# A change to a kernel

A Trainium2 kernel in Tile for eight cores. Each change is traced through the code before it is run; then its result is given, and at the end why.

## The reference

~~~python
import numpy as np
import jax
import jax.numpy as jnp
def _softmax(x, axis=-1):
    return jax.nn.softmax(x, axis=axis)
def _gelu(x):
    return jax.nn.gelu(x, approximate=True)
def _silu(x):
    return jax.nn.silu(x)
def _sigmoid(x):
    return jax.nn.sigmoid(x)
def _layernorm(x, axis=-1, eps=1e-5):
    m = jnp.mean(x, axis=axis, keepdims=True)
    v = jnp.var(x, axis=axis, keepdims=True)
    return (x - m) / jnp.sqrt(v + eps)
def _scatter_add(tgt, idx, src, axis=0):
    return tgt.at[idx].add(src)
def _segment_sum(src, seg, n):
    return jax.ops.segment_sum(src, seg, n)
kernel_name = 'mk_adj_preln_d1_adj_512_4799a3'
def setup_float32(seed: int = 0):
    np.random.seed(seed)
    _w = jnp.asarray
    def _rec_inputs():
        import jax
        import jax.numpy as jnp
        _gk = jax.random.key(0)
        x = -0.0002928 + 1 * jax.random.normal(jax.random.fold_in(_gk, 1), (8192, 512), jnp.float32)
        _a = jax.random.bernoulli(jax.random.fold_in(_gk, 2), 0.000488281, (8192, 8192))
        _a = jnp.logical_or(_a, jnp.swapaxes(_a, -1, -2))
        _a = jnp.logical_or(_a, jnp.eye(8192, dtype=bool))
        _af = _a.astype(jnp.float32)
        _af = _af * jax.random.uniform(jax.random.fold_in(_gk, 3), (8192, 8192), jnp.float32, 0.05, 5.41998)
        adj = _af
        return x, adj
    x, adj = _rec_inputs()
    def _L0_gnn_setup():
        import jax, jax.numpy as jnp
        import numpy as np
        N = 8192
        D = 512
        EPS = 1e-12
        key = jax.random.key(0)
        k1, k2 = jax.random.split(key)
        cur = jax.random.normal(k1, (N, D), dtype=jnp.float32)
        incidence_m = jax.random.normal(k2, (N, N), dtype=jnp.float32)
        return {'cur': cur, 'incidence_m': incidence_m}
    _L0_gnn_all = _L0_gnn_setup()
    _L0_gnn_in = {k: v for k, v in _L0_gnn_all.items() if k in ()}
    del _L0_gnn_all
    return {
        "x": x,
        "adj": adj,
    }
def reference_float32(x, adj):
    import jax
    import jax.numpy as jnp
    def _L0_gnn_ref(cur, incidence_m):
        import jax, jax.numpy as jnp
        import numpy as np
        N = 8192
        D = 512
        EPS = 1e-12
        mask = incidence_m > 0
        head = jax.lax.stop_gradient(mask.astype(incidence_m.dtype))
        head = head / jnp.maximum(jnp.sqrt(jnp.sum(head * head, axis=-1, keepdims=True)), EPS)
        inc = incidence_m + head
        edge_fea = inc @ cur
        edge_degree = jnp.sum(inc, axis=-1, keepdims=True)
        return edge_fea / edge_degree
    h = jnp.maximum(_layernorm(x, axis=-1), 0.0)
    x = x + _L0_gnn_ref(h, adj)
    return x
_drawn_inputs = setup_float32
def setup_float32(seed=0):
    import zlib
    import numpy as np
    out = dict(_drawn_inputs(seed))
    spreads = {}
    factors = {}
    for name, (base, spread) in spreads.items():
        noise = np.random.default_rng([zlib.crc32(name.encode()), seed]).standard_normal(out[name].shape)
        drawn = base * np.exp(spread * noise) if base else spread * noise
        out[name] = jnp.asarray(drawn.astype(out[name].dtype))
    for name, factor in factors.items():
        out[name] = (out[name] * factor).astype(out[name].dtype)
    return out
def setup_inputs():
    return {k: jnp.asarray(v).astype(jnp.bfloat16) for k, v in setup_float32(0).items()}
def reference(**inputs):
    out = reference_float32(**{k: v.astype(jnp.float32) for k, v in inputs.items()})
    return jax.tree.map(lambda v: v.astype(jnp.bfloat16), out)
~~~

## The kernel

This version passes the check below.

~~~python
import concourse.bass as bass
from concourse import mybir
AF = mybir.ActivationFunctionType
ALU = mybir.AluOpType
BF = mybir.dt.bfloat16
F16 = mybir.dt.float16
F32 = mybir.dt.float32
U32 = mybir.dt.uint32
ET = mybir.EngineType
GROUPS = [list(range(8))]
NB = 8
def input_shard_spec():
    return {
        "x": (("core_a", "core_b", "hbm"), None),
        "adj": (("core_a", "core_b", "hbm"), None),
    }
def kernel(tc, ins, outs):
    nc = tc.nc
    x, adj, out = ins["x"], ins["adj"], outs[0]
    adj_v = adj[:, :].rearrange("(i m c e) (r q f) -> m e q c i r f", i=4, m=4, c=32, e=2, r=8, q=4)
    out_v = out[:, :].rearrange("(r i m c e) d -> m e i c r d", r=8, i=4, m=4, c=32, e=2)
    x_v = x[:, :].rearrange("(i m c e) d -> m i c e d", i=4, m=4, c=32, e=2)
    with (
        tc.sbuf_pool(name="one", bufs=1) as one,
        tc.sbuf_pool(name="work", bufs=2) as wk,
        tc.psum_pool(name="ps", bufs=4) as pp,
    ):
        nc.scalar.preload_act_table_set("sqrt_and_others")
        xs = one.tile([128, 8, 512], BF, name="xs")
        A, S, SQ, RP, DEG, AT, PS = {}, {}, {}, {}, {}, {}, {}
        tiny = one.tile([128, 1], F32, name="tiny")
        nc.vector.memset(tiny[:], -1.1754944e-38)
        epsc = one.tile([128, 1], F32, name="epsc")
        nc.vector.memset(epsc[:], 1e-5)
        half = one.tile([128, 1], F32, name="half")
        nc.vector.memset(half[:], 4096.0)
        Bq = one.tile([128, 128], BF, name="Bq")
        nc.gpsimd.memset(Bq[:], 1.0)
        for q in range(4):
            v = Bq[32 * q:32 * q + 32, :].rearrange("p (b i) -> p b i", b=4)
            nc.gpsimd.affine_select(out=v, in_=v, compare_op=ALU.is_equal, fill=0.0, base=0,
                                    pattern=[[0, 4], [-1, 32]], channel_multiplier=1)
        sel = one.tile([128, 2, 4], F32, name="sel")
        nc.vector.memset(sel[:], 0.0)
        for q in range(4):
            nc.vector.memset(sel[32 * q:32 * q + 32, :, q:q + 1], 1.0)
        Ht = [one.tile([128, 8, 512], BF, name=f"H{t}") for t in range(8)]
        def load(b, eng):
            if b not in A:
                A[b] = wk.tile([128, 4, 8, 256], BF, name="a", bufs=3)
            for i in range(4):
                for q in range(4):
                    eng.dma_start(out=A[b][32 * q:32 * q + 32, i], in_=adj_v[b // 2, b % 2, q, :, i])
        def flat(b, i):
            return A[b][:, i].rearrange("p r f -> p (r f)")
        def junk():
            return wk.tile([128, 2048], BF, name="junk", bufs=1)
        def sign(b, i, cnt):
            nc.scalar.activation(junk()[:], flat(b, i), AF.Sign, bias=tiny[:], accum_out=cnt[:, i:i + 1])
        def dve_count(b, i, cnt):
            j = wk.tile([128, 2048], BF, name="hd", bufs=3)
            nc.vector.tensor_scalar(out=j[:], in0=flat(b, i), scalar1=0.0, scalar2=0.0, op0=ALU.is_gt, op1=ALU.add,
                                    accum_out=cnt[:, i:i + 1])
            nc.vector.tensor_scalar(out=cnt[:, i:i + 1], in0=cnt[:, i:i + 1], scalar1=2.0, scalar2=-2048.0,
                                    op0=ALU.mult, op1=ALU.add)
        def count_mm(b, ch, i0=0, i1=4):
            pc = pp.tile([128, 4], F32, name="pc", bufs=2)
            nc.tensor.matmul(pc[:, i0:i1], Bq[:], ch[:, i0:i1], start=True, stop=True)
            if i0 == 0:
                SQ[b] = wk.tile([128, 4], F32, name="sq", bufs=3)
            nc.scalar.activation(SQ[b][:, i0:i1], pc[:, i0:i1], AF.Sqrt, bias=half[:], scale=0.5)
        def recip_s(b, i0=0, i1=4):
            if i0 == 0:
                S[b] = wk.tile([128, 4], F32, name="s", bufs=3)
            nc.vector.tensor_scalar(out=S[b][:, i0:i1], in0=SQ[b][:, i0:i1], scalar1=1e-12, scalar2=None, op0=ALU.max)
            nc.vector.reciprocal(S[b][:, i0:i1], S[b][:, i0:i1])
        def asum(b, i):
            if i == 0:
                RP[b] = wk.tile([128, 4], F32, name="rp", bufs=3)
            nc.scalar.activation(junk()[:], flat(b, i), AF.Copy, accum_out=RP[b][:, i:i + 1])
        HD = {}
        def p_head(b, m, i0=0, i1=4):
            if (b, m) not in HD:
                HD[b, m] = wk.tile([128, 4, 8, 64], BF, name="hd", bufs=3)
            for i in range(i0, i1):
                nc.vector.tensor_scalar(out=HD[b, m][:, i], in0=A[b][:, i, :, 64 * m:64 * m + 64], scalar1=0.0,
                                        scalar2=S[b][:, i:i + 1], op0=ALU.is_gt, op1=ALU.mult)
        def p_add(b, m, i0=0, i1=4):
            hd = HD[b, m][:, i0:i1]
            nc.vector.tensor_tensor(out=hd, in0=A[b][:, i0:i1, :, 64 * m:64 * m + 64], in1=hd, op=ALU.add)
        def p_tr(b, m, i0=0, i1=4):
            if (b, m) not in AT:
                AT[b, m] = wk.tile([128, 8, 128], U32, name="AT", bufs=9)
            nc.vector.transpose(out=AT[b, m][:].rearrange("p r (i c) -> p i r c", i=4)[:, i0:i1],
                                in_=HD[b, m][:, i0:i1].bitcast(U32))
        def mm(b, m, e, r, d0=0, d1=512):
            if b == 0:
                ps = PS.setdefault((0, 0), None) or pp.tile([128, 512], F32, name="ps", bufs=4)
                PS[0, 0] = ps
                ps = ps[:, d0:d1]
            else:
                if (b, d0) not in PS:
                    PS[b, d0] = pp.tile([128, 512], F32, name="ps", bufs=4)
                ps = PS[b, d0][:, :d1 - d0]
            w = AT[b, m][:, r, :].bitcast(BF).rearrange("p (i e) -> p i e", e=2)
            nc.tensor.matmul(ps, w[:, :, e], Ht[2 * m + e][:, r, d0:d1],
                             start=(m + e + r == 0 and (b > 0 or d0 == 0)), stop=(m == 3 and e == 1 and r == 7))
        def deg_prep(b):
            hl2 = wk.tile([128, 2, 4], BF, name="hl2")
            nc.vector.tensor_copy(out=hl2[:, 0, :], in_=RP[b][:])
            nc.vector.tensor_tensor(out=hl2[:, 1, :], in0=RP[b][:], in1=hl2[:, 0, :], op=ALU.subtract)
            return hl2
        def deg_mm(b, hl2):
            pd = pp.tile([128, 8], F32, name="pd", bufs=2)
            nc.tensor.matmul(pd[:], Bq[:], hl2[:].rearrange("p a b -> p (a b)"), start=True, stop=True)
            return pd[:].rearrange("p (a b) -> p a b", a=2)
        def deg_fin(b, pd):
            dj = wk.tile([128, 2, 4], F32, name="dj")
            d1 = wk.tile([128, 1], F32, name="d1")
            deg = wk.tile([128, 1], F32, name="deg")
            nc.vector.tensor_tensor_reduce(out=dj[:, 0, :], in0=SQ[b][:], in1=sel[:, 0, :],
                                           scale=1.0, scalar=0.0, op0=ALU.mult, op1=ALU.add, accum_out=d1[:])
            nc.vector.tensor_tensor_reduce(out=dj[:], in0=pd, in1=sel[:],
                                           scale=1.0, scalar=d1[:], op0=ALU.mult, op1=ALU.add, accum_out=deg[:])
            nc.vector.reciprocal(deg[:], deg[:])
            DEG[b] = deg
        def fin(b, d0=0, d1=512):
            n = d1 - d0
            o = wk.tile([128, n], BF, name=f"o{n}")
            nc.vector.scalar_tensor_tensor(out=o[:], in0=PS[b, d0][:, :n], scalar=DEG[b][:], in1=xs[:, b, d0:d1],
                                           op0=ALU.mult, op1=ALU.add)
            recv = wk.tile([128, 8, n], BF, name="recv")
            with tc.collective(replica_groups=GROUPS, sems=1, shared_outs=[recv[:]]) as cc:
                inc = cc.remote_dma_broadcast_einops(recv[:], o[:], remote_sem=cc.sems[0],
                                                     repeat="R p f -> S p R f")
                cc.wait_inc(cc.sems[0], inc, acquire=[recv[:]])
            eng = nc.sync if b >= 6 else nc.gpsimd
            for i in range(4):
                eng.dma_start(out=out_v[b // 2, b % 2, i][:, :, d0:d1], in_=recv[32 * i:32 * i + 32])
        with tc.manual_schedule(engines={ET.PE, ET.DVE, ET.Activation, ET.SP}):
            for m in range(0, 4, 2):
                for i in range(4):
                    nc.sync.dma_start(
                        out=xs[32 * i:32 * i + 32, 2 * m:2 * m + 4, :].rearrange("c (m e) d -> c m (e d)", m=2),
                        in_=x_v[m:m + 2, i].rearrange("m c e d -> c m (e d)"))
            load(0, nc.sync)
            load(1, nc.sync)
            st = one.tile([128, 8, 6], F32, name="st")
            mv = one.tile([128, 8, 2], F32, name="mv")
            rstd = one.tile([128, 8], F32, name="rstd")
            nmr = one.tile([128, 8], F32, name="nmr")
            A[2] = wk.tile([128, 4, 8, 256], BF, name="a", bufs=3)
            a2 = A[2][:].rearrange("p i r f -> p (i r f)")
            hx = wk.tile([128, 6, 512], BF, name="recv")
            hl = ([hx[:, 0, :]] + [a2[:, 4096 * t + 1792:4096 * t + 2304] for t in range(2)]
                  + [hx[:, t, :] for t in range(1, 6)])
            ev = []
            def at(t, f, *args):
                ev.append((t, len(ev), f, args))
            def run():
                for _, _, f, args in sorted(ev, key=lambda v: v[:2]):
                    f(*args)
                ev.clear()
            CNT, HL2 = {}, {}
            def warm(n):
                PS[1, 0] = pp.tile([128, 512], F32, name="ps", bufs=4)
                for _ in range(n):
                    nc.tensor.matmul(PS[1, 0][:], Bq[:], xs[:, 0, :], start=True, stop=True)
            def do_sign(b, i, on_dve=False):
                if i == 0:
                    CNT[b] = wk.tile([128, 4], F16, name="cnt", bufs=3)
                with nc.allow_low_precision(reason="a count up to 2048 is exact in fp16"):
                    (dve_count if on_dve else sign)(b, i, CNT[b])
            def do_cmm(b, i0=0, i1=4):
                count_mm(b, CNT.pop(b), i0, i1)
            def do_deg_prep(b):
                HL2[b] = deg_prep(b)
            def do_deg(b):
                deg_fin(b, deg_mm(b, HL2.pop(b)))
            def piece(t, b, m):
                at(t, p_head, b, m)
                at(t + 2.2, p_add, b, m)
                at(t + 4.6, p_tr, b, m)
            def piece_now(t, b, m):
                at(t, p_head, b, m)
                at(t + 0.001, p_add, b, m)
                at(t + 0.002, p_tr, b, m)
            for t in range(8):
                nc.vector.bn_stats(out=st[:, t, :], in_=xs[:, t, :])
            for t in range(8):
                nc.vector.bn_aggr(out=mv[:, t, :], in_=st[:, t, :])
            do_sign(0, 0)
            nc.scalar.activation(rstd[:], mv[:, :, 1], AF.Sqrt, bias=epsc[:])
            do_sign(0, 1, True)
            nc.vector.reciprocal(rstd[:], rstd[:])
            nc.vector.scalar_tensor_tensor(out=nmr[:], in0=mv[:, :, 0], scalar=-1.0, in1=rstd[:],
                                           op0=ALU.mult, op1=ALU.mult)
            for t in range(2):
                nc.vector.tensor_scalar(out=hl[t], in0=xs[:, t, :], scalar1=mv[:, t, 0:1],
                                        scalar2=rstd[:, t:t + 1], op0=ALU.subtract, op1=ALU.mult)
            with tc.collective(replica_groups=GROUPS, sems=10, shared_outs=[h[:] for h in Ht]) as cc:
                used = []
                def bcast(t, d0, d1):
                    sem = cc.sems[len(used)]
                    used.append(sem)
                    dst = Ht[t][:, :, d0:d1]
                    inc = cc.remote_dma_broadcast_einops(dst, hl[t][:, d0:d1], remote_sem=sem,
                                                         repeat="R p f -> S p R f")
                    cc.wait_inc(sem, inc, acquire=[dst])
                def send(t):
                    if t < 2:
                        nc.vector.tensor_scalar(out=hl[t], in0=hl[t], scalar1=0.0, scalar2=None, op0=ALU.max)
                        bcast(t, 0, 256)
                        bcast(t, 256, 512)
                    else:
                        nc.scalar.activation(hl[t], xs[:, t, :], AF.Relu, bias=nmr[:, t:t + 1],
                                             scale=rstd[:, t:t + 1])
                        bcast(t, 0, 512)
                at(19, do_sign, 0, 2)
                at(20.5, do_sign, 0, 3, True)
                at(21.4, do_cmm, 0)
                at(21.7, warm, 18)
                at(22.2, recip_s, 0)
                for i in range(3):
                    at((21.9, 24, 26)[i], do_sign, 1, i)
                at(22.3, p_head, 0, 0)
                at(23.4, p_add, 0, 0)
                at(24.5, send, 0)
                at(24.6, send, 1)
                at(25, p_tr, 0, 0)
                at(26.6, do_sign, 1, 3, True)
                at(27.8, p_head, 0, 1)
                at(27.9, do_cmm, 1)
                at(28.7, recip_s, 1)
                at(29.1, p_head, 1, 0)
                at(29.4, p_add, 1, 0)
                at(29.5, p_tr, 1, 0)
                at(29.6, p_add, 0, 1)
                at(29.7, p_tr, 0, 1)
                for t in range(2, 8):
                    at(29.2, send, t)
                run()
            at(32, load, 2, nc.sync)
            for k, (m, b) in enumerate(((1, 1), (2, 0), (2, 1), (3, 0), (3, 1))):
                piece_now(35 + 3.6 * k, b, m)
            def mms(t, b, m, e):
                for r in range(8):
                    at(t + 0.263 * r, mm, b, m, e, r)
            for m in range(4):
                for b in range(2):
                    for e in range(2):
                        if m + b == 0:
                            for d0 in (0, 256):
                                for r in range(8):
                                    at(29 + 2.1 * e + d0 / 256 + 0.1 * r, mm, b, m, e, r, d0, d0 + 256)
                        else:
                            mms(29.8 + 8.4 * m + 4.2 * b + 2.1 * e, b, m, e)
            for i in range(4):
                at(34 + 2 * i, asum, 0, i)
                at(42 + 2 * i, asum, 1, i)
                at((46.5, 48.4, 50.3, 51.5)[i], do_sign, 2, i, i == 3)
                at(58.5 + 2 * i, do_sign, 3, i)
            at(50, load, 3, nc.sync)
            at(54.7, do_cmm, 2)
            at(55.4, recip_s, 2)
            for b in range(2):
                at(48 + b, do_deg_prep, b)
                at(56.5 + 0.3 * b, do_deg, b)
            LAST = ((0, 384), (384, 512))
            def T(b):
                return 64.2 + 16.8 * (b - 2)
            for b in range(2, NB):
                for m in range(4):
                    piece({2: 55.5 + 3.6 * m, 3: T(b) - 9.5 + 4 * m}.get(b, T(b) - 12 + 4.2 * m), b, m)
                    for e in range(2):
                        if b < NB - 1:
                            mms(T(b) + 4.2 * m + 2.1 * e, b, m, e)
                        else:
                            for d0, d1 in LAST:
                                for r in range(8):
                                    at(T(b) + 16.8 * d0 / 512 + (d1 - d0) / 512 * (4.2 * m + 2.1 * e + 0.26 * r),
                                       mm, b, m, e, r, d0, d1)
                for i in range(4):
                    at((T(b) + (4 if b == 2 else 0.8) if b < NB - 1 else T(b) - 8) + 2 * i, asum, b, i)
                    if b >= 4:
                        at(T(b) - 26 + 2 * i, do_sign, b, i)
                if b >= 3:
                    z = 0.4 if b == 3 else 0
                    at(T(b) - 13.6 + z, do_cmm, b)
                    at(T(b) - 12.4 + z, recip_s, b)
                if b >= 4:
                    at(T(b) - 45, load, b, nc.sync)
                at(T(b) + (15.8 if b < NB - 1 else 2), do_deg_prep, b)
                at(T(b) + (19.5 if b < NB - 1 else 5.5), do_deg, b)
            for b in range(NB - 1):
                at(T(b + 1) + 3 if b > 1 else 64.3 + 4 * b, fin, b)
            for d0, d1 in LAST:
                at(T(NB - 1) + 16.8 * d1 / 512 + 0.2, fin, NB - 1, d0, d1)
            run()
~~~

## The check

Each version is built for the chip and then run in the instruction-level simulator with its race detector on. The run must end, and the outputs must be finite and agree with the reference within bounds. A version can fail by a data race, a semaphore race, a deadlock, NaN or inf, wrong values, a read of memory that it has not written, or a refusal by the build. The simulator fills memory that was never written with NaN and refuses most reads of bytes that still belong to an earlier tile. Tile gives a tile its slot at its first write; tiles of one tag take their slots in the order in which the code first writes them, while other ready work may be reordered; a deadlock over slots is found when the kernel is built.

## Change 1, to the kernel above

~~~diff
--- before.py
+++ after.py
@@ -1,3 +1,4 @@
+import itertools
 import concourse.bass as bass
 from concourse import mybir
 AF = mybir.ActivationFunctionType
@@ -154,13 +155,14 @@
             hx = wk.tile([128, 6, 512], BF, name="recv")
             hl = ([hx[:, 0, :]] + [a2[:, 4096 * t + 1792:4096 * t + 2304] for t in range(2)]
                   + [hx[:, t, :] for t in range(1, 6)])
-            ev = []
+            ev, seq = [], itertools.count()
             def at(t, f, *args):
-                ev.append((t, len(ev), f, args))
-            def run():
-                for _, _, f, args in sorted(ev, key=lambda v: v[:2]):
+                ev.append((t, next(seq), f, args))
+            def run(until=1e9):
+                todo = sorted((v for v in ev if v[0] < until), key=lambda v: v[:2])
+                ev[:] = [v for v in ev if v[0] >= until]
+                for _, _, f, args in todo:
                     f(*args)
-                ev.clear()
             CNT, HL2 = {}, {}
             def warm(n):
                 PS[1, 0] = pp.tile([128, 512], F32, name="ps", bufs=4)
@@ -198,6 +200,20 @@
             for t in range(2):
                 nc.vector.tensor_scalar(out=hl[t], in0=xs[:, t, :], scalar1=mv[:, t, 0:1],
                                         scalar2=rstd[:, t:t + 1], op0=ALU.subtract, op1=ALU.mult)
+            for k, (m, b) in enumerate(((1, 1), (2, 0), (2, 1), (3, 0), (3, 1))):
+                piece_now(35 + 3.6 * k, b, m)
+            def mms(t, b, m, e):
+                for r in range(8):
+                    at(t + 0.263 * r, mm, b, m, e, r)
+            for m in range(4):
+                for b in range(2):
+                    for e in range(2):
+                        if m + b == 0:
+                            for d0 in (0, 256):
+                                for r in range(8):
+                                    at(29 + 2.1 * e + d0 / 256 + 0.1 * r, mm, b, m, e, r, d0, d0 + 256)
+                        else:
+                            mms(29.8 + 8.4 * m + 4.2 * b + 2.1 * e, b, m, e)
             with tc.collective(replica_groups=GROUPS, sems=10, shared_outs=[h[:] for h in Ht]) as cc:
                 used = []
                 def bcast(t, d0, d1):
@@ -237,41 +253,30 @@
                 at(29.5, p_tr, 1, 0)
                 at(29.6, p_add, 0, 1)
                 at(29.7, p_tr, 0, 1)
-                for t in range(2, 8):
+                for t in range(2, 6):
                     at(29.2, send, t)
-                run()
-            at(32, load, 2, nc.sync)
-            for k, (m, b) in enumerate(((1, 1), (2, 0), (2, 1), (3, 0), (3, 1))):
-                piece_now(35 + 3.6 * k, b, m)
-            def mms(t, b, m, e):
-                for r in range(8):
-                    at(t + 0.263 * r, mm, b, m, e, r)
-            for m in range(4):
-                for b in range(2):
-                    for e in range(2):
-                        if m + b == 0:
-                            for d0 in (0, 256):
-                                for r in range(8):
-                                    at(29 + 2.1 * e + d0 / 256 + 0.1 * r, mm, b, m, e, r, d0, d0 + 256)
-                        else:
-                            mms(29.8 + 8.4 * m + 4.2 * b + 2.1 * e, b, m, e)
+                for i in range(4):
+                    at(34 + 2 * i, asum, 0, i)
+                at(43, send, 6)
+                at(43.1, send, 7)
+                at(36.5, load, 2, nc.sync)
+                run(43.15)
             for i in range(4):
-                at(34 + 2 * i, asum, 0, i)
-                at(42 + 2 * i, asum, 1, i)
-                at((46.5, 48.4, 50.3, 51.5)[i], do_sign, 2, i, i == 3)
+                at(43.2 + 2 * i, asum, 1, i)
+                at((51.2, 53.1, 55, 52.7)[i], do_sign, 2, i, i == 3)
                 at(58.5 + 2 * i, do_sign, 3, i)
             at(50, load, 3, nc.sync)
-            at(54.7, do_cmm, 2)
-            at(55.4, recip_s, 2)
+            at(57.2, do_cmm, 2)
+            at(57.9, recip_s, 2)
             for b in range(2):
-                at(48 + b, do_deg_prep, b)
+                at(51 + b, do_deg_prep, b)
                 at(56.5 + 0.3 * b, do_deg, b)
             LAST = ((0, 384), (384, 512))
             def T(b):
                 return 64.2 + 16.8 * (b - 2)
             for b in range(2, NB):
                 for m in range(4):
-                    piece({2: 55.5 + 3.6 * m, 3: T(b) - 9.5 + 4 * m}.get(b, T(b) - 12 + 4.2 * m), b, m)
+                    piece({2: 58 + 3.6 * m, 3: T(b) - 9.5 + 4 * m}.get(b, T(b) - 12 + 4.2 * m), b, m)
                     for e in range(2):
                         if b < NB - 1:
                             mms(T(b) + 4.2 * m + 2.1 * e, b, m, e)
~~~

### Trace

1. The diff, in order.
 - `import itertools`; `seq` replaces `len(ev)`; `run(until)` runs only events below `until` and keeps the rest.
 - The five `piece_now` entries and the `mm` events of blocks 0 and 1 are registered before the collective (tags "hd", "AT", "ps"; tiles `Ht`).
 - Inside the collective: sends 2 to 5 stay at 29.2, sends 6 and 7 go to 43 and 43.1, `asum(0, i)` moves in, load 2 goes to 36.5, and `run(43.15)` replaces `run()`.
 - After it: `asum(1, i)`, `do_sign(2, i)`, `do_cmm(2)`, `recip_s(2)`, `do_deg_prep` and the pieces of block 2 get later times.

2. Event list. Is an event lost or run twice? `todo` takes `v[0] < until` and `ev[:]` keeps `v[0] >= until`: a clean partition. `next(seq)` stays unique after the partial run, so `v[:2]` never ties. The final `run()` has `until=1e9`, and the last time is near 165. Nothing is lost.

3. What now runs inside the collective on PE. Block 0, m=0 starts at 29.0. Block 1, m=0 is at 34.0 and 36.1; block 0, m=1 at 38.2 and 40.3. Block 1, m=1, e=0 starts at 42.4, so r=0,1,2 (42.926) fall inside and r=3 (43.189) outside. These read `Ht[0]` to `Ht[3]` only. Sends 0 and 1 are at 24.5 and 24.6, and sends 2 and 3 at 29.2. Each `bcast` ends in `cc.wait_inc(sem, inc, acquire=[dst])`, issued in program order ahead of the matmul that reads that `dst`. The first reader of `Ht[2]` is at 38.2, after the acquire at 29.2. Who writes the bytes before the read: the remote broadcasts, with the acquire naming exactly that slice. For sends 0 and 1 the two halves 0:256 and 256:512 are acquired separately, and block 0's m=0 reads match those halves. Block 1 reads all 512 columns after both acquires.

4. Matmul operands. `AT[0,0]` is written at 25, `AT[1,0]` at 29.5, `AT[0,1]` at 29.7, `AT[1,1]` at 35.002, `AT[0,2]` at 38.602. Their first uses are 29.0, 34.0, 38.2, 42.4 and 46.6. `AT[1,2]` at 42.202 precedes 50.8; `AT[0,3]` at 45.802 precedes 55; `AT[1,3]` at 49.402 precedes 59.2. No key is missing and every writer comes first.

5. PSUM. `warm` at 21.7 creates `PS[1,0]`; block 1 reuses it and its first matmul has start=True. Block 0 starts at d0=0, e=0, r=0 only; d0=256 begins at 30.0 with start False. The Trainium skill's PSUM page states that a first matmul clears the bits of the whole bank, so the d0=256 half overwrites on its first pass. Both groups then accumulate across the collective's exit, which names no PSUM. Closed.

6. Semaphores of the collective. Two sends with two broadcasts make 4, and six sends with one make 6: ten of `sems=10`. The index comes from `len(used)`, so no semaphore is shared. Splitting the sends in time changes no count.

7. Can moving sends 6 and 7 close a cycle? ACT ahead of them holds Relu 2 to 5 and `asum(0, 0..3)` at 34, 36, 38, 40. The `asum` calls read `A[0]`, loaded at the start, and write `junk`, used by ACT alone. ACT's Sqrt from `count_mm(1)` needs the PE matmul at 27.9, which is ahead of every `Ht` matmul. So Relu 6 waits on nothing that needs `Ht[6]` from a peer. PE's readers of `Ht[6]` are m=3, at 55 and later. Each core runs the same order, so the peers' sends come as well. No cycle appears.

8. Load 2 is the sharper question. `hl[1] = a2[1792:2304]` and `hl[2] = a2[5888:6400]` lie inside `A[2]`, and they are the sources of broadcasts 1 and 2. Load 2 formerly stood after the collective's exit; now it stands inside at 36.5. Can it overwrite a source still being read? In program order both broadcasts (24.6 and 29.2) come first. The first range straddles i=0 and i=1 of `A[2]` (boundary 2048), the second i=2 and i=3 (boundary 6144). So all sixteen load DMAs have a tile-level overlap in bytes with a source: all 32-partition slices of i=0..3 meet `hl[1]` or `hl[2]`. The broadcast takes `hl[t][:, d0:d1]` as an operand, so the write-after-read edge is one that Tile records and waits on. The receive count alone would not show that the local read ended; how the broadcast reports its local completion is not printed. The exit formerly stood between as well. This stays a residual risk, not a shown fault.

9. Does load 2 stall anything else? SP's next work is load 3 at 50, and it waits on DMA reads only. The slot of `A[2]` was taken at its first write through `hl[1]`, so no new slot is asked for.

10. Tag "a", three slots. Load 3 at 50 needs `A[0]`: last readers are `asum(0,3)` at 40 and `p_add(0,3)` at 45.801. Load 4 at 52.8 needs `A[1]`: `asum(1,3)` at 49.2 and `p_add(1,3)` at 49.401. Load 5 at 69.6 needs `A[2]`, whose later readers are `p_add(2,3)` at 71 and `asum(2,3)` at 74.2. SP then waits for DVE and ACT; between 69.6 and 74.2 those readers need data already loaded, not load 5. No cycle.

11. Tag "hd", three slots. Block 2 heads are at 58, 61.6, 65.2, 68.8, with transposes at 62.6, 66.2, 69.8, 73.4. Block 3 heads start at 71.5 and 75.5. At most two are live at once, and the count tile at 52.7 stands alone. Tag "AT" has nine: the ninth is `AT[2,0]` at 62.6; the tenth at 66.2 needs `AT[0,0]`, read on PE by about 33. PE's block 2 uses at 64.2, 68.4, 72.6, 76.8 follow their transposes.

12. Block 2 counts: `CNT[2]` is allocated at i=0 (51.2); i=3 on DVE at 52.7; i=1 and 2 at 53.1 and 55; `do_cmm` at 57.2, `recip_s` at 57.9, head at 58. `RP[1]` is complete at 49.2 and `do_deg_prep(1)` is at 52; `do_deg` at 56.5 and 56.8 finds `HL2` and `SQ` present. `SQ[3]` at 67.8 reuses `SQ[0]`, last read at 56.5. All in order.

13. Weighing. No operand changes shape or engine, and no slot, bank or semaphore count is exceeded. The riskiest new access is load 2 over the broadcast sources inside the collective; the overlap of `hl[1]` and `hl[2]` with every load DMA closes it as far as Tile tracks the broadcast's read. The early `Ht` reads close on `acquire=[dst]`. The forecast is a pass, with a race on load 2 as the leading alternative.

Verdict before the run: it passes the check (chance of passing: 75 in 100).

### Result

The version passed the check.

## Why change 1 passed

A near version read memory that it had not written, or went out of bounds:

~~~text
concourse.bass_interp.WorkerFailure: Worker process crashed during simulation: 1 (exit code 1), 2 (exit code 1), 3 (exit code 1), 4 (exit code 1), 5 (exit code 1), 6 (exit code 1), 7 (exit code 1), 8 (exit code 1)
Worker 1 raised RuntimeError: Attempt to read data for sbuf tensor rp_429 (id: 59) accessed memory that's partially uninitialized
(The other workers' errors are in this exception's `raised`, and on stderr.)
~~~

From that version to this one:

~~~diff
--- before.py
+++ after.py
@@ -270,5 +270,5 @@
             at(57.9, recip_s, 2)
             for b in range(2):
-                at(48 + b, do_deg_prep, b)
+                at(51 + b, do_deg_prep, b)
                 at(56.5 + 0.3 * b, do_deg, b)
             LAST = ((0, 384), (384, 512))
~~~

The version passes because `deg_prep(1)` still reads a finished row-sum tile. `asum` writes one column of `RP[1]` per call, and `at(43.2 + 2 * i, asum, 1, i)` puts those calls at 43.2, 45.2, 47.2 and 49.2. `do_deg_prep` copies all four columns at once, with `in_=RP[b][:]`. With `at(51 + b, do_deg_prep, b)` the read of `RP[1]` stands at 52, after the last write.

The near version keeps `at(48 + b, do_deg_prep, b)`, so the read of block 1 stands at 49, ahead of column 3 at 49.2. Its message names `rp_429` as "partially uninitialized", which fits three columns written out of four; block 0 at 48 was safe, its last `asum` being at 40. The rule comes from the code: events are issued in sorted time order, and a read placed before its write has no dependency that could delay it. The message confirms it. In the kernel before the change, `at(42 + 2 * i, asum, 1, i)` ended at 48, below 49.

The earlier `Ht` reads hold by `acquire=[dst]`: each matmul waits for its slice's count. Load 2 inside the collective is not in any `acquire`. Its order after the broadcasts that read `hl[1]` and `hl[2]` rests on Tile's tracking of those sources, and the race detector reported nothing.

The trace in hindsight. The forecast was right. Step 12 decided it: "`RP[1]` is complete at 49.2 and `do_deg_prep(1)` is at 52", which is the order that the near version breaks. Step 13 ranked load 2 as the riskiest access instead, and did not name this margin.

Step 9 is false if its words "it waits on DMA reads only" mean load 3: that load reuses the slot of `A[0]`, whose last readers are `asum(0, 3)` at 40 on ACT and `p_add(0, 3)` at 45.801 on DVE, as step 10 says.

Step 8 left open how the broadcast's local read is tracked, which is not printed. The pass shows only that the simulator reported no race there, not how that read is tracked; the chip was not run.

To carry over. When the writers of a tile that is filled column by column are moved later in a timed event list, compare the last column's time with the time of every whole-tile reader, for each block separately.
